# A change to a kernel

A Trainium2 kernel in Tile. Each change is traced through the code before it is run; then its result is given, and at the end why.

## The inputs

From the reference program:

~~~python
kernel_name = 'mk_adj_preln_d2_adj_512_122af1'
def setup_inputs(seed: int = 0):
    np.random.seed(seed)
    _w = jnp.asarray
    def _rec_inputs():
        import jax
        import jax.numpy as jnp
        _gk = jax.random.key(seed)
        x = -0.0002928 + 1 * jax.random.normal(jax.random.fold_in(_gk, 1), (3327, 512), jnp.float32)
        _a = jax.random.bernoulli(jax.random.fold_in(_gk, 2), 0.00480914, (3327, 3327))
        _a = jnp.logical_or(_a, jnp.swapaxes(_a, -1, -2))
        _a = jnp.logical_or(_a, jnp.eye(3327, dtype=bool))
        _af = _a.astype(jnp.float32)
        _af = _af * jax.random.uniform(jax.random.fold_in(_gk, 3), (3327, 3327), jnp.float32, 0.05, 5.41998)
        adj = _af
        return x, adj
    x, adj = _rec_inputs()
    def _L0_gnn_setup():
        import jax, jax.numpy as jnp
        import numpy as np
        N = 8192
        D = 512
        key = jax.random.key(seed)
        ks = jax.random.split(key, 6)
        s = 1.0 / np.sqrt(D)
        return {'x': jax.random.normal(ks[0], (N, D), jnp.float32), 'spatial_encoding': jax.random.normal(ks[1], (N, N), jnp.float32), 'edge_encoding': jax.random.normal(ks[2], (N, N), jnp.float32), 'Wq': jax.random.normal(ks[3], (D, D), jnp.float32) * s, 'bq': jnp.zeros((D,), jnp.float32), 'Wk': jax.random.normal(ks[4], (D, D), jnp.float32) * s, 'bk': jnp.zeros((D,), jnp.float32), 'Wv': jax.random.normal(ks[5], (D, D), jnp.float32) * s, 'bv': jnp.zeros((D,), jnp.float32)}
    _L0_gnn_all = _L0_gnn_setup()
    _L0_gnn_in = {k: v for k, v in _L0_gnn_all.items() if k in ('Wq', 'bq', 'Wk', 'bk', 'Wv', 'bv', )}
    del _L0_gnn_all
    def _L1_gnn_setup():
        import jax, jax.numpy as jnp
        import numpy as np
        N = 4096
        D_IN = 512
        D_OUT = 512
        key = jax.random.key(seed)
        k1, k2, k3 = jax.random.split(key, 3)
        X = jax.random.normal(k1, (N, D_IN), dtype=jnp.float32)
        A = jax.random.uniform(k2, (N, N), dtype=jnp.float32)
        W = jax.random.normal(k3, (D_OUT, D_IN), dtype=jnp.float32) * (1.0 / np.sqrt(D_IN))
        return {'X': X, 'A': A, 'W': W}
    _L1_gnn_all = _L1_gnn_setup()
    _L1_gnn_in = {k: v for k, v in _L1_gnn_all.items() if k in ('W', )}
    del _L1_gnn_all
    return {
        "x": x,
        "adj": adj,
        "L0_gnn_Wq": _L0_gnn_in["Wq"],
        "L0_gnn_bq": _L0_gnn_in["bq"],
        "L0_gnn_Wk": _L0_gnn_in["Wk"],
        "L0_gnn_bk": _L0_gnn_in["bk"],
        "L0_gnn_Wv": _L0_gnn_in["Wv"],
        "L0_gnn_bv": _L0_gnn_in["bv"],
        "L1_gnn_W": _L1_gnn_in["W"],
    }
~~~

## The kernel

This version passes the check below. Parts that the changes do not touch are left out, as marked.

~~~python
import itertools
import math
from contextlib import ExitStack, contextmanager
import concourse.bass as bass
import concourse.tile as tile
from concourse import mybir
from concourse.masks import make_identity
from concourse._compat import with_exitstack
F32 = mybir.dt.float32
AF = mybir.ActivationFunctionType
ALU = mybir.AluOpType
AX = mybir.AxisListType
P = 128
BW = 512
# ... lines 15 to 17 left out
ORDER = ("p5", "p1", "p6", "p7", "p2", "p3", "p4")
B_OF = {"p1": "B11", "p2": "B21", "p3": "B22", "p4": "T4", "p5": "T1", "p6": "T2", "p7": "T3"}
A_OF = {"p1": "A11", "p2": "A12", "p3": "S4", "p4": "A22", "p5": "S1", "p6": "S2", "p7": "S3"}
SUMS = ("S3", "S1", "S2", "S4")
HALF = 13
PAIRS = 6
STRIPS = (0, 14)
HT = (7, 6)
H = tuple(n * P for n in HT)
Q = tuple(n * P // 2 for n in HT)
# ... lines 28 to 41 left out
):
    nc = tc.nc
    N = out.shape[0]
    NP, D = x.shape
    DC = D // P
    NT = NP // P
    scale = 1.0 / math.sqrt(D)
    E = D // 2
# ... lines 50 to 56 left out
    banks = ctx.enter_context(tc.tile_pool(name="banks", bufs=1, space=bass.MemoryType.PSUM))
    def large(k, shape, name):
        return arena.tile(shape, F32, name=name, tag=f"large{k}")
    def mid(k, shape, name):
        return arena.tile(shape, F32, name=name, tag=f"mid{k}")
    def half(k, shape, name):
        return arena.tile(shape, F32, name=name, tag=f"half{k}")
    def bank(k, name):
        return banks.tile([P, BW], F32, name=name, tag=f"bank{k}")
    def ring(*slots):
        turn = itertools.cycle(slots)
        def take(shape, name):
            kind, k = next(turn)
            return kind(k, shape, name)
        return take
    @contextmanager
    def in_order(*engines):
        traced = nc.cur_bb.bb.instructions
        before = traced[-1]
        yield
        begin = next(k for k in reversed(range(len(traced))) if traced[k] is before) + 1
        last = {}
        for ins in traced[begin:]:
            if ins.engine in engines:
                if ins.engine in last:
                    tc.add_manual_dep(ins, last[ins.engine].name,
                                      mybir.DependencyInfo(mybir.DependencyClass.NoSync, mybir.DependencyReason.DATA),
                                      reason="in_order")
                last[ins.engine] = ins
    const = ctx.enter_context(tc.tile_pool(name="const", bufs=1))
    dram = ctx.enter_context(tc.tile_pool(name="dram", bufs=1, space=bass.MemoryType.DRAM))
    small = ctx.enter_context(tc.tile_pool(name="small", bufs=4))
    ident = const.tile([P, P], F32, name="ident")
    make_identity(nc, ident)
    mhalf = const.tile([P, 1], F32, name="mhalf")
    nc.vector.memset(mhalf, -0.5)
    ones = const.tile([P, 1], F32, name="ones")
    nc.vector.memset(ones, 1.0)
    pad = const.tile([P, 1], F32, name="pad")
    nc.vector.memset(pad, 0.0)
    if N < NP:
        nc.gpsimd.affine_select(pad, pad, pattern=[[0, 1]], compare_op=ALU.is_gt, fill=-1000.0,
                                base=N - (NT - 1) * P, channel_multiplier=-1)
    padding = const.tile([P, 1], F32, name="padding")
    nc.vector.tensor_scalar(padding, pad, -1e-3, None, op0=ALU.mult)
    bq_sb = const.tile([P, DC], F32, name="bq_sb")
    nc.sync.dma_start(bq_sb, bq)
    tot = const.tile([P, NT], F32, name="tot")
    E_AT = {"A12": 0, "A22": 1, "A11": 2, "S1": 3, "S3": 4, "S2": 5, "S4": 6}
    qd = dram.tile([P, DC, NP], F32, name="qd")
    pd = [[dram.tile([P, len(E_AT), H[s]], F32, name=f"p{s}_{t}") for t in range(HALF)] for s in range(2)]
    sumd = [[dram.tile([P, len(SUMS), H[s]], F32, name=f"sum{s}_{t}") for t in range(HALF)] for s in range(2)]
    totd = dram.tile([1, NP], F32, name="totd")
    x1d = [dram.tile([P, D], F32, name=f"x1d{i}") for i in range(NT)]
    rowd = [[dram.tile([P, D], F32, name=f"row{g}_{i}") for i in range(NT)] for g in range(3)]
    t2d = [[dram.tile([P, 4, P], F32, name=f"t2{g}_{t}") for t in range(PAIRS + 1)] for g in range(3)]
# ... lines 113 to 120 left out
        yield nc.vector.tensor_sub(b[7], b[2], b[5])
    def diagonal(a, r0, c0):
        lo, hi = max(r0, c0), min(r0 + P, c0 + a.shape[-1])
        return (slice(lo - c0, hi - c0), ident[:, lo - r0 : hi - r0]) if lo < hi else None
    def norm(src):
        st = small.tile([P, 6], F32, name="st")
        nc.vector.bn_stats(st, src)
        mv = small.tile([P, 2], F32, name="mv")
        nc.vector.bn_aggr(mv, st)
        ve = small.tile([P, 1], F32, name="ve")
# ... lines 131 to 139 stand in the diff
    B = {"m1": 0, "p2": 2, "p3": 3, "p5": 4, "p6": 5, "p7": 6, "p4": 7}
    hp = [large(k, [P, 7, 2, n * P], f"hp{k}") for k, (_, n) in enumerate(PACKS)]
    def h_of(t, product, c):
        k = next(k for k, (a, n) in enumerate(PACKS) if a <= t < a + n)
        o = (t - PACKS[k][0]) * P
        return hp[k][:, A[product], c, o : o + P]
    def psum_ring(*ks):
        turn = itertools.cycle(ks)
        return lambda name: bank(next(turn), name)
    x_bank, y_bank, z_bank, tp_bank = psum_ring(0, 1), psum_ring(2, 3), psum_ring(4, 5), psum_ring(6, 7)
    class Chain:
        before = None
        def __init__(self, product, first, more, last):
            X, Y, Z = x_bank("X"), y_bank("Y"), z_bank("Z")
            product(Y, "m1", True)
            first(0, Y, -1)
            product(Z, "p5", True)
            first(3, Z, -1)
            product(X, "p2", True)
            more(0, X)
            product(Y, "p6", False)
            first(1, Y, -1)
            Chain.finish()
            product(Z, "p3", False)
            more(1, Z)
            product(Y, "p7", False)
            more(3, Y)
            def rest():
                product(Y, "p4", False)
                first(2, Y, 1)
                last()
            Chain.before = rest
        @staticmethod
        def finish():
            if Chain.before:
                Chain.before()
            Chain.before = None
    x_ring = ring(*((mid, k) for k in range(10, 15)), (half, 13), (half, 14))
    n_ring = ring(*((mid, k) for k in range(4)))
    def load_x(i, queue=nc.sync):
        xt = x_ring([P, D], "xt")
        queue.dma_start(xt, x[i * P : (i + 1) * P])
        return xt
    order = [(k, t + y * HALF) for k in TURN for t in range(PACKS[k][0], sum(PACKS[k])) for y in range(2)]
    first = {i: load_x(i, nc.scalar) for _, i in order[:6]}
    def blocks(slots, name):
        return [b[:, k] for b in (half(j, [P, 2, 2, E], name) for j in slots) for k in range(2)]
    w_q, w_k = ([half(k, [P, 2, D], name) for k in slots] for name, slots in (("wq", (0, 1)), ("wk", (2, 3))))
# ... lines 188 to 191 left out
    u = const.tile([P, DC], F32, name="u")
    ps = [bank(k, "mm") for k in range(DC)]
# ... lines 194 to 197 left out
    for r in range(DC):
        for z in range(2):
            nc.scalar.mul(M[2 * (r // 2) + z][:, r % 2], ps[r][:, z * E : (z + 1) * E], scale)
    pu = bank(4, "pu")
    for r in range(DC):
        for c in range(DC):
            nc.tensor.matmul(pu[:, r : r + 1], w_k[c // 2][:, c % 2, r * P : (r + 1) * P], bq_sb[:, c : c + 1],
                             start=c == 0, stop=c == DC - 1)
    nc.vector.tensor_scalar(u, pu[:, :DC], scale, None, op0=ALU.mult)
    for _ in four_differences(M):
        pass
    nc.scalar.mul(M[0], M[0], -1.0)
    def h_transposed(k):
# ... lines 211 to 219 stand in the diff
                nc.tensor.transpose(pt[:, c], ht[:, c * P : (c + 1) * P], ident)
            w = slice((i % HALF - a) * P, (i % HALF - a + 1) * P)
            if i < HALF:
                nc.scalar.copy(hp[k][:, 0:2, :, w], pt.rearrange("p (a c) e -> p a c e", a=2))
            else:
                nc.scalar.copy(hp[k][:, 2, :, w], pt[:, 2:4])
                nc.vector.tensor_add(hp[k][:, 3, :, w], hp[k][:, 2, :, w], pt[:, 0:2])
                nc.vector.tensor_add(hp[k][:, 5, :, w], hp[k][:, 0, :, w], pt[:, 0:2])
        nc.vector.tensor_add(hp[k][:, 4], hp[k][:, 3], hp[k][:, 0])
        nc.vector.tensor_add(hp[k][:, 6], hp[k][:, 1], hp[k][:, 4])
    def project_q(k):
        a, n = PACKS[k]
        w = n * P
        qs = [half(8 + j, [P, 2, BW], "qs") for j in range(4)]
        def chain(o):
# ... lines 235 to 238 left out
            def first(j, ps, sign):
                d = 2 * (j % 2) + o
                nc.scalar.activation(qs[j][:, o, :w], ps[:, :w], AF.Identity, bias=u[:, d : d + 1], scale=float(sign))
            def more(j, ps):
                nc.vector.tensor_add(qs[j][:, o, :w], qs[j][:, o, :w], ps[:, :w])
            def last():
                if o == 1:
                    for j in range(4):
                        y, z = divmod(j, 2)
                        i = (y * HALF + a) * P
                        nc.gpsimd.dma_start(qd[:, 2 * z : 2 * z + 2, i : i + w], qs[j][:, :, :w])
            Chain(product, first, more, last)
# ... lines 251 to 253 left out
    for k, then in itertools.zip_longest(TURN, TURN[1:]):
        if then is not None:
# ... lines 256 to 258 left out
    g_rings = ring(*((mid, k) for k in range(4))), ring(*((mid, k) for k in range(4, 8)))
    o_ring = ring((mid, 8), (mid, 9))
    e_ring = ring((mid, 10), (mid, 11))
    acc_ring = ring((mid, 13), (mid, 14))
    q_slots = ((0, 14, 1, 2, 3, 4, 5, 6), (7, 14, 8, 9, 10, 11, 12, 13))
    def queries(n):
        s, q = groups[n]
        wd = Q[s]
# ... lines 267 to 272 left out
    def more_queries(n, qt):
        wd = Q[groups[n][0]]
        qt += [half(k, [P, 2, Q[0]], "qt")[:, :, :wd] for k in q_slots[n % 2][4:]]
        for _ in four_differences(qt):
# ... lines 277 to 279 left out
    def adjacency(s, q, t):
        wd, c = Q[s], q * Q[s]
        g = [take([P, 2, Q[0]], f"g{k}")[:, :, :wd] for k, take in enumerate(g_rings)]
        for k in range(2):
            r0, c0 = (k * HALF + t) * P, STRIPS[s] * P
# ... lines 285 to 287 left out
    class Pair:
        def __init__(self, n, t):
            self.n, self.t = n, t
            self.s, self.q = groups[n]
            self.wd, self.c = Q[self.s], self.q * Q[self.s]
            self.g = adjacency(self.s, self.q, t)
        def to(self, dst):
            return dst[self.s][self.t][:, :, self.c : self.c + self.wd]
        def sum_of_adjacency(self, m):
            g, t, s = self.g, self.t, self.s
            if m == 0:
                self.o = o_ring([P, 2, Q[0]], "o")[:, :, : self.wd]
# ... lines 300 to 302 left out
            for k, y in parts:
                d = diagonal(o, (k * HALF + t) * P, STRIPS[s] * P + y * H[s] + self.c)
                if d:
                    nc.vector.tensor_add(o[:, d[0]], o[:, d[0]], d[1])
            if m == 1:
                nc.gpsimd.dma_start(self.to(sumd)[:, 0:2], self.o)
        def multiply(self, qt):
            wd, g = self.wd, self.g
            a = [g[0][:, 0], g[0][:, 1], g[1][:, 0], g[1][:, 1]]
            def product(ps, name, start):
                for k in range(2):
                    nc.tensor.matmul(ps[:, :wd], h_of(self.t, name, k), qt[B[name]][:, k], start=start and k == 0,
                                     stop=k == 1, skip_group_check=True)
            def first(n, ps, sign):
                nc.vector.scalar_tensor_tensor(a[n], a[n], 2.0, ps[:, :wd], op0=ALU.mult,
                                               op1=ALU.add if sign > 0 else ALU.subtract)
                if n == 2:
                    nc.scalar.activation(g[1], g[1], AF.Exp, **({"bias": pad} if self.t == HALF - 1 else {}))
                    nc.gpsimd.dma_start(self.to(pd)[:, 0:2], g[1])
                beside[{0: 0, 3: 1, 1: 3, 2: 4}[n]]()
            def more(n, ps):
                nc.vector.tensor_add(a[n], a[n], ps[:, :wd])
                if n == 1:
                    nc.scalar.activation(g[0], g[0], AF.Exp)
                beside[{0: 2, 1: 5, 3: 6}[n]]()
            Chain(product, first, more, lambda: None)
        def s3(self):
            self.e = e_ring([P, 2, Q[0]], "e")[:, :, : self.wd]
            nc.vector.tensor_add(self.e[:, 0], self.g[0][:, 0], self.g[0][:, 1])
        def s1(self):
            s1 = self.g[0][:, 1]
            nc.vector.tensor_add(s1, s1, self.g[1][:, 1])
            nc.gpsimd.dma_start(self.to(pd)[:, 2:4], self.g[0])
        def s2(self):
# ... lines 337 to 345 stand in the diff
            if self.t == 0 and m == 0:
                Pair.acc = acc_ring([P, 2, Q[0]], "acc")[:, :, : self.wd]
            acc, new = Pair.acc, self.last if m else self.g[0][:, 1]
            if self.t == 0:
# ... lines 350 to 370 stand in the diff
            pairs[k] = Pair(*steps[k])
    def beside_of(k):
        def on(j, what, *args):
            if 0 <= j < len(steps):
                getattr(pairs[j], what)(*args)
        def difference():
            if k < len(steps) and steps[k][1] >= 6:
                next(more_of, None)
        return (
            lambda: (on(k - 2, "s4"), on(k - 2, "gather", 0)),
            lambda: (on(k - 1, "s3"), on(k - 2, "gather", 1)),
            lambda: on(k + 1, "sum_of_adjacency", 0),
            lambda: on(k + 1, "sum_of_adjacency", 1),
            lambda: (on(k - 2, "total", 0), difference()),
            lambda: (on(k - 2, "total", 1), on(k - 1, "s1")),
            lambda: on(k - 1, "s2"),
        )
    coming = queries(0)
    for _ in more_queries(0, coming):
# ... lines 390 to 392 left out
    for m in range(2):
        pairs[0].sum_of_adjacency(m)
    more_of = iter(())
    with in_order(*(e.engine for e in (nc.vector, nc.tensor, nc.gpsimd, nc.sync))):
        for k, (n, t) in enumerate(steps):
            if t == 0:
                qt = coming
            fetch(k + 2)
            if t == 2 and n + 1 < len(groups):
                coming = queries(n + 1)
                more_of = more_queries(n + 1, coming)
            beside = beside_of(k)
            pairs[k].multiply(qt)
        k = len(steps)
        beside = beside_of(k)
# ... lines 408 to 419 stand in the diff
            nc.vector.tensor_sub(other, tot[:, NT - 2 : NT - 1], tot[:, NT - 1 :])
            nc.vector.scalar_tensor_tensor(tot[:, NT - 1 :], other, padding, tot[:, NT - 1 :], op0=ALU.mult, op1=ALU.add)
        within = small.tile([P, NT], F32, name="within")
        nc.vector.tensor_scalar(within, tot, SMALL, None, op0=ALU.is_ge)
        good = small.tile([P, NT], F32, name="good")
        nc.vector.scalar_tensor_tensor(good, tot, LARGE, within, op0=ALU.is_le, op1=ALU.mult)
        most = small.tile([P, 2], F32, name="most")
        nc.vector.tensor_reduce(most[:, 0:1], tot, axis=AX.X, op=ALU.max)
        nc.vector.tensor_reduce(most[:, 1:2], tot, axis=AX.X, op=ALU.min)
        ps = bank(ROLE["p8"], "p8")
# ... lines 430 to 436 stand in the diff
        nc.vector.scalar_tensor_tensor(one[:, 3:4], one[:, 2:3], RATIO, one[:, 1:2], op0=ALU.mult, op1=ALU.is_ge)
        nc.vector.scalar_tensor_tensor(one[:, 3:4], one[:, 0:1], NT * P - 0.5, one[:, 3:4], op0=ALU.is_ge, op1=ALU.mult)
        nc.vector.tensor_scalar(bad, one[:, 3:4], 0.5, None, op0=ALU.is_lt)
    sd = const.tile([P, NT], F32, name="sd")
    rs = const.tile([P, NT], F32, name="rs")
    def weights(src):
        w = [half(k, [P, 2, D], "w") for k in (12, 13)]
# ... lines 444 to 458 stand in the diff
    def other_weights():
        wv_w1.append(weights(w1T))
    parts = {}
    def view(k, j):
        if k not in parts:
            n = PACKS[k][1]
            parts[k] = large(k, [P, n, 4, Q[0]], f"part{k}")
        return parts[k][:, j]
    def turns(*views):
        turn = itertools.cycle(views)
# ... lines 469 to 475 stand in the diff
        free = [view(k, j)[:, 2 * m : 2 * m + 2] for k, j in ((2, 2), (3, 0), (3, 1), (3, 2)) for m in range(2)]
        free = [f.rearrange("p a w -> p (a w)") for f in free] + [mid(k, [P, H[0]], f"ct{k}") for k in range(10)]
        for s in range(2):
# ... lines 479 to 485 stand in the diff
    out_ring = ring((half, 12), (half, 13), *spare[3:])
    xr_last = ring(*((half, k) for k in (4, 5, 6, 7)), (mid, 10), (mid, 11))
    out_last = ring((half, 12), (half, 13), *spare[2:], (half, 14))
    def left(g, s, what, t):
        js = [HALF - 1] if t is None else [t, t + PAIRS]
        a = a_ring().rearrange("p a w -> p (a w)")[:, : len(js) * H[s]].rearrange("p (k w) -> p k w", k=len(js))
        for k, j in enumerate(js):
            if g == 0:
                nc.sync.dma_start(a[:, k], pd[s][j][:, E_AT[what], :])
                continue
            if what in SUMS:
                nc.sync.dma_start(a[:, k], sumd[s][j][:, SUMS.index(what), :])
                continue
            y, z = int(what[1]) - 1, int(what[2]) - 1
            r0, c0 = (z * HALF + j) * P, STRIPS[s] * P + y * H[s]
            nc.sync.dma_start(a[:, k], adjT[r0 : r0 + P, c0 : c0 + H[s]])
            d = diagonal(a[:, k], r0, c0)
# ... lines 503 to 505 left out
    class Right:
        def __init__(self, g, r, t):
            self.g, self.r = g, r
            self.its = (HALF - 1,) if t is None else (t, t + PAIRS)
            self.n = len(self.its)
            self.t2 = t2d[g][PAIRS if t is None else t]
        def rows(self, dst, h, z):
            for k, i in enumerate(self.its):
                src = rowd[self.g][h * HALF + i]
                nc.sync.dma_start(dst[:, k], src if z is None else src[:, z * E : (z + 1) * E])
        def load(self):
            n, r = self.n, self.r
            self.b = b_ring([P, 8, P], "b")
            self.own = self.b[:, 0 : 2 * n].rearrange("p (k z) e -> p k (z e)", k=n)
            if r in ("p5", "p6"):
                self.two = r_ring([P, 2, D], "rows")[:, :n]
                self.rows(self.two, 0, None)
            if r in ("p7", "p4"):
                self.one = r_ring([P, 2, E], "rows")[:, :n]
                if r == "p7":
                    self.rows(self.one, 1, 1)
                else:
                    nc.sync.dma_start(self.one, self.t2[:, 0 : 2 * n].rearrange("p (k z) e -> p k (z e)", k=n))
            if r != "p5":
                self.rows(self.own, *{"p1": (0, 0), "p6": (1, 1), "p7": (0, 1), "p2": (1, 0), "p3": (1, 1), "p4": (1, 0)}[r])
        def make(self):
            own, r = self.own, self.r
# ... lines 533 to 543 left out
    class Step:
        def __init__(self, g, r, s, t, right):
            self.g, self.r, self.s, self.t, self.right = g, r, s, t, right
        def load(self):
            self.a = left(self.g, self.s, A_OF[self.r], self.t)
        def sums(self):
            if self.t is None:
                return
            self.o = o_ring3()[:, :, : Q[self.s]]
            four_sums(self.o, self.a.rearrange("p k y w -> p (k y) w"))
        def multiply(self, ps):
            a, b, w = self.a, self.right.b, Q[self.s]
            if self.t is None:
                for k, (y, z) in enumerate(((0, 0), (0, 1), (1, 0), (1, 1))):
                    nc.tensor.matmul(ps[("p2", "p3", "p4", "p8")[k]][:, :w], b[:, z], a[:, 0, y],
                                     start=k == 3, stop=True)
                return
            o = self.o
            for r, i, m in (
                ("p1", 0, a[:, 0, 0]), ("p6", 5, o[:, 2]), ("p7", 6, o[:, 0]), ("p5", 4, o[:, 1]),
                ("p2", 2, a[:, 1, 0]), ("p3", 3, o[:, 3]), ("p4", 7, a[:, 1, 1]),
            ):
                nc.tensor.matmul(ps[r][:, :w], b[:, i], m, start=self.t == 0,
                                 stop=self.t == PAIRS - 1 and r in ("p1", "p5", "p6", "p7"))
    def gather(ct, r, s, ps):
        hw, qw = H[s], Q[s]
        def region(y, z):
            return [ct[y][2 * z + k] for k in range(2)]
        place = {"p5": (1, 1), "p1": (0, 0)}.get(r)
        if place:
            to = region(*place)
        else:
            to = [cts["to"][k][:, :hw] for k in range(2)]
        p = {k: v[:, :qw] for k, v in ps.items()}
        lo, hi = slice(0, qw), slice(qw, hw)
        r11, r12, r21, r22 = region(0, 0), region(0, 1), region(1, 0), region(1, 1)
        def settle(w):
            for k in range(2):
                if r == "p6":
                    nc.vector.tensor_sub(r12[k][:, w], to[k][:, w], r11[k][:, w])
                elif r == "p7":
                    nc.vector.tensor_add(r21[k][:, w], to[k][:, w], r12[k][:, w])
                    nc.vector.tensor_sub(r12[k][:, w], r22[k][:, w], r12[k][:, w])
                    nc.vector.tensor_sub(r22[k][:, w], r21[k][:, w], r22[k][:, w])
                elif not place:
                    into = {"p2": r11, "p3": r12, "p4": r21}[r]
                    nc.vector.tensor_add(into[k][:, w], into[k][:, w], to[k][:, w])
        c11, c12, c21, c22 = to[0][:, lo], to[1][:, lo], to[0][:, hi], to[1][:, hi]
        nc.scalar.copy(c11, p["p1"])
        nc.vector.tensor_sub(c22, p["p6"], c11)
        nc.vector.tensor_add(c21, c22, p["p7"])
        nc.vector.tensor_sub(c12, c22, p["p5"])
        nc.vector.tensor_sub(c22, c21, p["p5"])
        nc.vector.tensor_add(c11, c11, p["p2"])
        nc.vector.tensor_sub(c12, p["p3"], c12)
        if r == "p4" and s == 1:
# ... lines 600 to 665 stand in the diff
        o = (out_ring if spot is None else out_last)([P, D], "r")
        nc.scalar.activation(o[:, c0:c1], pt[:, c0:c1], AF.Relu, scale=sd[:, i : i + 1])
        nc.vector.tensor_add(o[:, c0:c1], o[:, c0:c1], xr[:, c0:c1])
        store(out[i * P : i * P + n, c0:c1], o[:n, c0:c1], n)
    every = (*range(PAIRS), None)
    rights = {(g, r, t): Right(g, r, t) for g in range(3) for r in ORDER for t in every}
    steps = [Step(g, r, s, t, rights[g, r, t]) for g in range(3) for r in ORDER for s in range(2) for t in every]
    between = {}
    def number_of(g, r, s, t):
        return ((g * len(ORDER) + r) * 2 + s) * len(every) + t
    def at(k, what, *args):
        between.setdefault(k, []).append((what, args))
    early = []
    for g in range(3):
        for n, r in enumerate(ORDER):
# ... lines 681 to 737 stand in the diff
def general_kernel(
    ctx: ExitStack,
    tc: tile.TileContext,
    x: bass.AP,
    adj: bass.AP,
    adjT: bass.AP,
    wq: bass.AP,
    wk: bass.AP,
    wvT: bass.AP,
    bq: bass.AP,
    bv: bass.AP,
    w1T: bass.AP,
    out: bass.AP,
):
    nc = tc.nc
    N, D = x.shape
    DC = D // P
    NT = (N + P - 1) // P
    NB = (N + BW - 1) // BW
    TB = BW // P
    scale = 1.0 / math.sqrt(D)
    def rows(i):
        return min(P, N - i * P)
    def width(b):
        return min(BW, N - b * BW)
    def tiles_of(b):
        return range(b * TB, min(NT, (b + 1) * TB))
# ... lines 765 to 767 left out
    def load(dst, src, n):
        for a, z in pieces(n):
            nc.sync.dma_start(dst[a:z], src[a:z])
    def store(dst, src, n):
        for a, z in pieces(n):
            nc.gpsimd.dma_start(dst[a:z], src[a:z])
    const = ctx.enter_context(tc.tile_pool(name="const", bufs=1))
    held = ctx.enter_context(tc.tile_pool(name="held", bufs=1))
    work = ctx.enter_context(tc.tile_pool(name="work", bufs=2))
    psum = ctx.enter_context(tc.tile_pool(name="psum", bufs=2, space=bass.MemoryType.PSUM))
    dram = ctx.enter_context(tc.tile_pool(name="dram", bufs=1, space=bass.MemoryType.DRAM))
# ... lines 779 to 786 left out
    def h1(i):
        b, t = divmod(i, TB)
        return qh[b][: rows(i), :, t * P : (t + 1) * P]
    x1d = [dram.tile([rows(i), D], F32, name=f"x1d{i}") for i in range(NT)]
    def layernorm(dst, src, n):
        st = work.tile([P, 6], F32, name="st")
        nc.vector.bn_stats(st[:n], src)
        mv = work.tile([P, 2], F32, name="mv")
# ... lines 795 to 797 left out
        rstd = work.tile([P, 1], F32, name="rstd")
        nc.gpsimd.tensor_tensor(rstd[:n], ve[:n], mhalf[:n], op=ALU.pow)
        nc.vector.tensor_scalar(dst, src, mv[:n, 0:1], rstd[:n], op0=ALU.subtract, op1=ALU.mult)
    with tc.tile_pool(name="kv", bufs=1) as kv:
        hT = [kv.tile([P, DC, width(b)], F32, name=f"hT{b}") for b in range(NB)]
        v = [kv.tile([P, D], F32, name=f"v{i}") for i in range(NT)]
        with tc.tile_pool(name="proj", bufs=1) as proj:
            def load_x(i):
                xt = proj.tile([P, D], F32, name="xt", bufs=4)
# ... lines 807 to 815 left out
            bv_sb = proj.tile([P, D], F32, name="bv_sb")
# ... lines 817 to 832 left out
            def h_transposed(b):
                for i in tiles_of(b):
                    n, t = rows(i), i % TB
                    xt = first[i] if b == 0 else load_x(i)
# ... lines 837 to 841 left out
            def project(b):
                wd = width(b)
# ... lines 844 to 866 left out
        S = {}
        def scores(i):
# ... lines 869 to 872 left out
            for c in range(NB):
                wd = width(c)
# ... lines 875 to 877 left out
            xt = work.tile([P, D], F32, name="xr")
            load(xt[:n], x[i * P : i * P + n], n)
            for c in range(NB):
                wd = width(c)
# ... lines 882 to 889 left out
            sums = work.tile([P, NB], F32, name="sums")
            for c in range(NB):
                wd = width(c)
                nc.scalar.activation(ch[c][:n, :wd], ch[c][:n, :wd], AF.Exp, bias=nmx[:n],
                                     accum_out=sums[:n, c : c + 1])
            tot = work.tile([P, 1], F32, name="tot")
            nc.vector.reduce_sum(tot[:n], sums[:n], axis=AX.X)
            rs = work.tile([P, 1], F32, name="rs")
# ... lines 898 to 913 left out
        def attend(i):
            n = rows(i)
            _, xt, rs = S[i]
# ... lines 917 to 937 left out
    with tc.tile_pool(name="conv", bufs=1) as conv:
# ... lines 939 to 941 left out
        dg = [conv.tile([P, 1], F32, name=f"dg{i}") for i in range(NT)]
        sd = [conv.tile([P, 1], F32, name=f"sd{i}") for i in range(NT)]
        def chunk(j, b, diagonal):
            m, wd = rows(j), width(b)
# ... lines 946 to 957 left out
        def temp(b, axt):
# ... lines 959 to 965 left out
        waiting = None
        for b in range(NB):
            wd = width(b)
            acc = [psum.tile([P, BW], F32, name="mm", bufs=4) for _ in range(DC)]
            for j in range(NT):
# ... lines 971 to 975 left out
                if j == 1 and waiting:
                    temp(*waiting)
# ... lines 978 to 982 left out
        for b in range(NB):
            its = tiles_of(b)
            acc = [psum.tile([P, D], F32, name="mm", bufs=4) for _ in its]
            res = []
            for i in its:
                xr = conv.tile([P, D], F32, name="x1", bufs=8)
                load(xr, x1d[i], rows(i))
                res.append(xr)
            for j in range(NT):
# ... lines 992 to 997 left out
                if j == 1 and waiting:
                    temp(*waiting)
# ... lines 1000 to 1006 left out
def kernel(x, adj, L0_gnn_Wq, L0_gnn_bq, L0_gnn_Wk, L0_gnn_bk, L0_gnn_Wv, L0_gnn_bv, L1_gnn_W):
# ... lines 1008 to 1035 left out
    for name, a in ins.items():
        arrays[f"in_{name}_dram"] = a
        args.append(nc.dram_tensor(f"in_{name}_dram", a.shape, mybir.dt.from_np(a.dtype), kind="ExternalInput").ap())
    out = nc.dram_tensor("out_dram", x.shape, F32, kind="ExternalOutput").ap()
    with tile.TileContext(nc) as tc:
        with tc.tile_pool(name="flag", bufs=1) as flag:
# ... lines 1042 to 1048 left out
~~~

## The check

Each version is built for the chip and then run in the instruction-level simulator with its race detector on. The run must end, and the outputs must be finite and agree with the reference within bounds. A version can fail by a data race, a semaphore race, a deadlock, NaN or inf, wrong values, a read of memory that it has not written, or a refusal by the build. The simulator fills memory that was never written with NaN and refuses most reads of bytes that still belong to an earlier tile. Tile gives a tile its slot at its first write; tiles of one tag take their slots in the order in which the code first writes them, while other ready work may be reordered; a deadlock over slots is found when the kernel is built. The race detector takes semaphore waits and drains, with what follows from them, as order. Queue order serves between TensorE's matmuls and transposes, except in the row-tile case below; on another engine it does not order a compute instruction's write after an earlier compute instruction's read, whatever the distance. It also counts as data races, when nothing orders them, two engines on one PSUM bank and 32-partition quadrant, reads included; two matmuls from different row tiles of one tiling mode into one bank and quadrant; and two Pool instructions in which different Q7 cores both read or both write the same 16 partitions, the cores being counted from each operand's start partition. A wait on an engine's compute instruction covers its earlier compute instructions. Most reads of SBUF or PSUM bytes last written under another tensor's name are refused, padding included.

## Change 1, to the kernel above

~~~diff
--- before.py
+++ after.py
@@ -131,9 +131,11 @@
         nc.vector.tensor_scalar(ve, mv[:, 1:2], EPS, None, op0=ALU.add)
         rstd = small.tile([P, 1], F32, name="rstd")
         nc.gpsimd.tensor_tensor(rstd, ve, mhalf, op=ALU.pow)
-        nb = small.tile([P, 1], F32, name="nb")
-        nc.vector.scalar_tensor_tensor(nb, mv[:, 0:1], -1.0, rstd, op0=ALU.mult, op1=ALU.mult)
-        return rstd, nb
+        def bias():
+            nb = small.tile([P, 1], F32, name="nb")
+            nc.vector.scalar_tensor_tensor(nb, mv[:, 0:1], -1.0, rstd, op0=ALU.mult, op1=ALU.mult)
+            return nb
+        return rstd, bias
     PACKS = ((0, 4), (4, 3), (7, 3), (10, 3))
     TURN = (1, 2, 0, 3)
     A = {"m1": 0, "p2": 1, "p4": 2, "p5": 3, "p6": 4, "p7": 5, "p3": 6}
@@ -211,9 +213,9 @@
         a, n = PACKS[k]
         for _, i in (o for o in order if o[0] == k):
             xt = first.pop(i) if i in first else load_x(i)
-            rstd, nb = norm(xt)
+            rstd, bias = norm(xt)
             ht = n_ring([P, D], "ht")
-            nc.scalar.activation(ht, xt, AF.Relu, bias=nb, scale=rstd)
+            nc.scalar.activation(ht, xt, AF.Relu, bias=bias(), scale=rstd)
             nc.gpsimd.dma_start(rowd[0][i], ht)
             pt = tp_bank("tp").rearrange("p (c e) -> p c e", c=DC)
             for c in range(DC):
@@ -337,9 +339,7 @@
             nc.vector.tensor_add(self.e[:, 1], self.g[0][:, 0], self.g[0][:, 1])
             nc.gpsimd.dma_start(self.to(pd)[:, 4:6], self.e)
         def s4(self):
-            if self.t % 2 == 0:
-                Pair.fours = mid(12, [P, 2, Q[0]], "s4")
-            self.last = Pair.fours[:, self.t % 2, : self.wd]
+            self.last = fours[:, self.t % 2, : self.wd]
             nc.vector.tensor_add(self.last, self.e[:, 1], self.g[1][:, 0])
             nc.gpsimd.dma_start(self.to(pd)[:, 6], self.last)
         def gather(self, m):
@@ -350,21 +350,20 @@
                 nc.scalar.copy(acc[:, m], new)
             else:
                 nc.vector.tensor_add(acc[:, m], acc[:, m], new)
-        def total(self, m):
+        def total(self, m, own=None):
             if self.t < HALF - 1:
                 return
-            acc, ps = Pair.acc, tp_bank("tot")
+            acc, ps = Pair.acc, own or tp_bank("tot")
             nc.tensor.matmul(ps[:1, : self.wd], ones, acc[:, m], start=True, stop=True)
+            row = acc[:1, m]
             if m == 0:
-                Pair.second = ps
-                return
-            lower, upper = acc[:1, 0], acc[:1, 1]
-            nc.vector.tensor_copy(upper, Pair.second[:1, : self.wd])
-            nc.vector.tensor_sub(lower, ps[:1, : self.wd], upper)
-            c0 = STRIPS[self.s] * P
-            dst = totd[:, c0 : c0 + 2 * H[self.s]].rearrange("o (y w) -> o y w", y=2)
-            nc.gpsimd.dma_start(dst[:, :, self.c : self.c + self.wd], acc[:1])
+                nc.vector.tensor_copy(row, ps[:1, : self.wd])
+            else:
+                nc.vector.tensor_sub(row, ps[:1, : self.wd], acc[:1, 0])
+            c0 = (STRIPS[self.s] + (1 - m) * HT[self.s]) * P + self.c
+            nc.gpsimd.dma_start(totd[:, c0 : c0 + self.wd], row)
     pairs = {}
+    fours = mid(12, [P, 2, Q[0]], "s4")
     steps = [(n, t) for n in range(len(groups)) for t in range(HALF)]
     def fetch(k):
         if k < len(steps):
@@ -408,12 +407,17 @@
         for what in beside[:2]:
             what()
         Chain.finish()
-        for what in (*beside[5:], *beside_of(k + 1)):
+        for what in (*beside[5:], *beside_of(k + 1)[:2]):
             what()
-    nc.sync.dma_start(tot, totd[0].rearrange("(i p) -> p i", p=P))
+    def totals():
+        for m in range(2):
+            pairs[len(steps_of_scores) - 1].total(m, bank(ROLE["p8"], "tot"))
+        nc.sync.dma_start(tot, totd[0].rearrange("(i p) -> p i", p=P))
+    steps_of_scores = steps
     ROLE = {"p1": 0, "p6": 2, "p7": 4, "p5": 6, "p2": 7, "p3": 1, "p4": 5, "p8": 3}
     def seven():
         return {r: bank(ROLE[r], r) for r in ("p1", "p6", "p7", "p5", "p2", "p3", "p4")}
+    verdict = []
     def judge():
         if N < NP:
             other = small.tile([P, 1], F32, name="other")
@@ -430,7 +434,9 @@
         nc.tensor.matmul(ps[:1, :NT], ones, good, start=True, stop=True)
         for k in range(2):
             nc.tensor.transpose(ps[:1, (k + 1) * P : (k + 2) * P], most[:, k : k + 1], ident)
-        one = small.tile([1, 4], F32, name="one")
+        verdict.append(ps)
+    def judged():
+        ps, one = verdict[0], small.tile([1, 4], F32, name="one")
         nc.vector.reduce_sum(one[:, 0:1], ps[:1, :NT], axis=AX.X)
         nc.vector.tensor_reduce(one[:, 1:2], ps[:1, P : 2 * P], axis=AX.X, op=ALU.max)
         nc.vector.tensor_reduce(one[:, 2:3], ps[:1, 2 * P : 3 * P], axis=AX.X, op=ALU.min)
@@ -444,15 +450,19 @@
         for c in range(DC):
             nc.sync.dma_start(w[c // 2][:, c % 2], src[c * P : (c + 1) * P])
         return [w[c // 2][:, c % 2] for c in range(DC)]
+    mh = const.tile([P, NT], F32, name="mh")
+    nc.vector.memset(mh, -0.5)
+    dg = const.tile([P, NT], F32, name="dg")
+    bvs = []
     def prepare():
         wv_w1.append(weights(wvT))
-        nc.vector.reciprocal(rs, tot)
+        bvs.append(half(11, [P, D], "bv_sb"))
+        nc.sync.dma_start(bvs[0], bass.AP(tensor=bv.tensor, offset=bv.offset, ap=[[0, P], [1, D]]))
         LD = adjT.shape[1]
-        dg = const.tile([P, NT], F32, name="dg")
         with nc.allow_non_contiguous_dma(reason="the diagonal, once"):
             nc.sync.dma_start(dg, bass.AP(tensor=adjT.tensor, offset=adjT.offset, ap=[[LD + 1, P], [P * (LD + 1), NT]]))
-        mh = const.tile([P, NT], F32, name="mh")
-        nc.vector.memset(mh, -0.5)
+    def prepared():
+        nc.vector.reciprocal(rs, tot)
         nc.vector.tensor_scalar(dg, dg, 1.0, None, op0=ALU.add)
         nc.gpsimd.tensor_tensor(sd, dg, mh, op=ALU.pow)
     wv_w1 = []
@@ -469,7 +479,7 @@
         return lambda: view(*next(turn))
     a_ring = turns((0, 0), (0, 1), (0, 2), (0, 3), (1, 0))
     o_ring3 = turns((1, 1), (1, 2), (2, 0))
-    b_ring = ring(*((half, k) for k in (0, 1, 2, 3, 8, 9, 10, 11)))
+    b_ring = ring(*((half, k) for k in (0, 1, 2, 3, 8, 9, 10)))
     r_ring = ring(*((half, k) for k in (4, 5, 6, 7)))
     cts = {}
     def set_up():
@@ -479,7 +489,7 @@
             cts[s] = [[free.pop()[:, : H[s]] for d in range(DC)] for y in range(2)]
         cts["to"] = [free.pop() for k in range(2)]
     spare = [(mid, k) for k in range(10, 15)]
-    job_ring = ring(*spare[3:], (half, 14))
+    job_ring = ring(*spare[2:], (half, 14))
     h_ring = ring(*spare[:2])
     ts_ring = ring(*spare[:3])
     xr_ring = ring(*spare[:3], (half, 14))
@@ -600,66 +610,61 @@
             settle(lo)
         nc.vector.tensor_add(c21, c21, p["p4"])
         nc.vector.tensor_add(c22, c22, p["p8"])
-        if r == "p4" and s == 1:
-            settle(hi)
-        else:
-            settle(slice(0, hw))
+        return lambda: settle(hi if r == "p4" and s == 1 else slice(0, hw))
     def where(i):
         s = int(i >= STRIPS[1])
         return (s, *divmod(i - STRIPS[s], HT[s]))
     class Job:
-        def __init__(self, s, j):
-            self.s, self.j = s, j
+        def __init__(self, k, s, j):
+            self.k, self.s, self.j = k, s, j
         def load(self):
-            s, j, w, c0 = self.s, self.j, H[self.s], STRIPS[self.s] * P
-            self.s1, *self.a = (job_ring([P, H[0]], "job")[:, :w] for _ in range(3))
-            nc.sync.dma_start(self.s1, sumd[s][j][:, 1])
-            for k in range(2):
-                r0 = (k * HALF + j) * P
-                nc.sync.dma_start(self.a[k], adjT[r0 : r0 + P, c0 : c0 + w])
+            s, j, w = self.s, self.j, H[self.s]
+            self.a, self.b = (job_ring([P, H[0]], "job")[:, :w] for _ in range(2))
+            r0, c0 = (self.k * HALF + j) * P, STRIPS[s] * P
+            nc.sync.dma_start(self.a, sumd[s][j][:, 1 + self.k])
+            nc.sync.dma_start(self.b, adjT[r0 : r0 + P, c0 : c0 + w])
+            self.d = diagonal(self.b, r0, c0)
         def make(self):
-            before = self.s1
-            for k, a in enumerate(self.a):
-                nc.vector.tensor_add(a, a, before)
-                d = diagonal(a, (k * HALF + self.j) * P, STRIPS[self.s] * P)
-                if d:
-                    nc.vector.tensor_add(a[:, d[0]], a[:, d[0]], d[1])
-                nc.gpsimd.dma_start(sumd[self.s][self.j][:, 2 + k], a)
-                before = a
+            nc.vector.tensor_add(self.a, self.a, self.b)
+            if self.d:
+                nc.vector.tensor_add(self.a[:, self.d[0]], self.a[:, self.d[0]], self.d[1])
+            nc.gpsimd.dma_start(sumd[self.s][self.j][:, 2 + self.k], self.a)
     def times_weights(i, w):
         s, y, k = where(i)
         ps = bank(ROLE["p8"], "p8")
         for d in range(DC):
             nc.tensor.matmul(ps, cts[s][y][d][:, k * P : (k + 1) * P], w[d], start=d == 0, stop=d == DC - 1)
         return ps
-    attended = []
+    xts = {}
+    def attend_load(i):
+        xts[i] = view(2, 1).rearrange("p a w -> p (a w)")[:, len(xts) % 3 * D :][:, :D]
+        nc.scalar.dma_start(xts[i], x[i * P : (i + 1) * P])
     def attend(i):
-        if not attended:
-            bv_sb = mid(12, [P, D], "bv_sb")
-            nc.sync.dma_start(bv_sb, bass.AP(tensor=bv.tensor, offset=bv.offset, ap=[[0, P], [1, D]]))
-            attended.append(bv_sb)
-        xt = view(2, 1).rearrange("p a w -> p (a w)")[:, len(attended) % 3 * D :][:, :D]
-        attended.append(i)
-        nc.sync.dma_start(xt, x[i * P : (i + 1) * P])
-        ps = times_weights(i, wv_w1[0])
+        xt, ps = xts[i], times_weights(i, wv_w1[0])
         nc.vector.scalar_tensor_tensor(xt, ps, rs[:, i : i + 1], xt, op0=ALU.mult, op1=ALU.add)
-        nc.vector.tensor_add(xt, xt, attended[0])
+        nc.vector.tensor_add(xt, xt, bvs[0])
         nc.gpsimd.dma_start(x1d[i], xt)
-        rstd, nb = norm(xt)
+        normed[i] = norm(xt)
+    def attended(i):
         h1 = h_ring([P, D], "h1")
-        nc.scalar.activation(h1, xt, AF.Relu, bias=nb, scale=rstd)
+        nc.scalar.activation(h1, xts[i], AF.Relu, bias=normed[i][1](), scale=normed[i][0])
         nc.gpsimd.dma_start(rowd[1][i], h1)
+    normed = {}
     def temp(i):
         ps = times_weights(i, wv_w1[1])
         ts = ts_ring([P, D], "ts")
         nc.scalar.mul(ts, ps, sd[:, i : i + 1])
         nc.gpsimd.dma_start(rowd[2][i], ts)
+    xrs = {}
+    def finish_load(i, z=(0, 1), spot=None):
+        c0, c1 = z[0] * E, (z[-1] + 1) * E
+        xrs[i] = (xr_ring if spot is None else xr_last)([P, D], "xr")
+        nc.scalar.dma_start(xrs[i][:, c0:c1], x1d[i][:, c0:c1])
     def finish(i, z=(0, 1), spot=None):
         s, y, k = where(i)
         n = min(P, N - i * P)
         c0, c1 = z[0] * E, (z[-1] + 1) * E
-        xr = (xr_ring if spot is None else xr_last)([P, D], "xr")
-        nc.sync.dma_start(xr[:, c0:c1], x1d[i][:, c0:c1])
+        xr = xrs[i]
         pt = bank(ROLE["p8"] if spot is None else spot, "pt")
         for d in range(c0 // P, c1 // P):
             nc.tensor.transpose(pt[:, d * P : (d + 1) * P], cts[s][y][d][:, k * P : (k + 1) * P], ident)
@@ -681,57 +686,79 @@
             for t, e in enumerate(every):
                 k = number_of(g, n, 0, t)
                 rh = rights[g, r, e]
-                lead = 3 if n == 0 else 7
-                for what, when in ((rh.load, k - lead), (rh.make, k - 2 if n == 0 else k - 4)):
+                lead, make = (3, 2) if g and n == 0 else (5, 3)
+                for what, when in ((rh.load, k - lead), (rh.make, k - make)):
                     if when < 0:
                         early.append(what)
                     else:
                         at(when, what)
-    for g, what in ((0, attend), (1, temp), (2, finish)):
-        for t, i in {2: 0, 3: 1, 4: 2, 5: 3}.items():
-            at(number_of(g, 5, 1, t), what, i)
-        for t, i in enumerate((4, 5, 6, 14, 15, 16)):
-            at(number_of(g, 6, 0, t), what, i)
-        for t, its in {1: (7,), 2: (8, 9), 3: (10,), 4: (11, 12), 5: (13,)}.items():
-            for i in its:
-                at(number_of(g, 6, 1, t), what, i)
-        if g < 2:
-            for k, i in enumerate((*range(20, 26), *range(17, 20))):
-                at(number_of(g + 1, 0, 0, 0) + 2 * k, what, i)
-    for t, i in enumerate((17, 18, 19)):
-        at(number_of(2, 6, 1, t), finish, i)
-    for t, i in enumerate(range(20, NT)):
-        at(number_of(2, 4, 0, t), finish, i, (1,))
-    at(number_of(0, 0, 0, 1), prepare)
-    at(number_of(0, 0, 1, 1), judge)
-    at(number_of(1, 1, 0, 4), other_weights)
-    jobs = [Job(s, j) for s in range(2) for j in range(HALF)]
-    k0, k1 = number_of(0, 0, 0, 4), number_of(1, 1, 1, 2)
+    jobs = [Job(k, s, j) for k in range(2) for s in range(2) for j in range(HALF)]
+    k0, k1 = number_of(0, 0, 1, 0), number_of(1, 5, 0, 0) - 4
     for n, job in enumerate(jobs):
         k = k0 + n * (k1 - k0) // len(jobs)
         at(k, job.load)
         at(k + 2, job.make)
-    for k in range(2):
+    def rows(g, k, i, *z):
+        if g == 0:
+            at(k - 1, attend_load, i)
+            at(k, attend, i)
+            at(k + 1, attended, i)
+        elif g == 1:
+            at(k, temp, i)
+        else:
+            at(k - 1, finish_load, i, *z)
+            at(k, finish, i, *z)
+    for g in range(3):
+        for t, i in {2: 0, 3: 1, 4: 2, 5: 3}.items():
+            rows(g, number_of(g, 5, 1, t), i)
+        for t, i in enumerate((4, 5, 6, 14, 15, 16)):
+            rows(g, number_of(g, 6, 0, t), i)
+        for t, its in {1: (7,), 2: (8, 9), 3: (10,), 4: (11, 12), 5: (13,)}.items():
+            for i in its:
+                rows(g, number_of(g, 6, 1, t), i)
+        if g < 2:
+            for k, i in enumerate((*range(20, 26), *range(17, 20))):
+                rows(g, number_of(g + 1, 0, 0, 0) + 2 * k, i)
+    for t, i in enumerate((17, 18, 19)):
+        rows(2, number_of(2, 6, 1, t), i)
+    for t, i in enumerate(range(20, NT)):
+        rows(2, number_of(2, 4, 0, t), i, (1,))
+    for k, what in ((1, totals), (2, prepare), (6, prepared), (8, judge), (9, judged)):
+        at(k, what)
+    at(number_of(1, 1, 0, 4), other_weights)
+    for k in range(3):
         steps[k].load()
     for what in early:
         what()
-    steps[0].sums()
-    for k, step in enumerate(steps):
-        if k + 2 < len(steps):
-            steps[k + 2].load()
-        if k + 1 < len(steps):
-            steps[k + 1].sums()
+    for k in range(2):
+        steps[k].sums()
+    banks_of = {}
+    def run(k):
+        step = steps[k]
+        if k + 3 < len(steps):
+            steps[k + 3].load()
         if step.t == 0:
-            ps = seven()
+            banks_of.update(seven())
         if not cts:
             set_up()
         if step.t is None:
-            ps["p8"] = bank(ROLE["p8"], "p8")
-        step.multiply(ps)
-        if step.t is None:
-            gather(cts[step.s], step.r, step.s, ps)
+            banks_of["p8"] = bank(ROLE["p8"], "p8")
+        step.multiply(banks_of)
+        rest = gather(cts[step.s], step.r, step.s, banks_of) if step.t is None else None
+        if k + 2 < len(steps):
+            steps[k + 2].sums()
+        if rest:
+            rest()
         for what, args in between.get(k, ()):
             what(*args)
+    last = number_of(2, 6, 1, 0)
+    with in_order(*(e.engine for e in (nc.vector, nc.tensor, nc.gpsimd, nc.scalar, nc.sync))):
+        for k in range(last):
+            run(k)
+    for k in range(last, len(steps)):
+        run(k)
+    for i in range(20, NT):
+        finish_load(i, (0,), True)
     for n, i in enumerate(range(20, NT)):
         finish(i, (0,), (0, 2, 4, 6, 7, 1)[n])
 @with_exitstack
~~~

### Trace

1. The diff, hunk by hunk.
 - `norm` returns a closure `bias`, which forms `nb` when called; `h_transposed` calls it at once.
 - `s4` uses one tile `fours` (tag mid12) for all pairs.
 - `total` handles each half by itself: row `acc[:1, m]`, one DMA each to `totd`, optional bank `own`.
 - The tail of the score loop drops the last pair's totals; `totals` runs later, in bank 3.
 - `judge` is split from `judged`; `prepare` from `prepared`; `bv_sb` moves to half11; `b_ring` drops to 7 slots.
 - `job_ring` is mid12, 13, 14 and half14; a `Job` does one sum with two tiles.
 - `gather` returns its settling as a lambda.
 - `attend` and `finish` are split into load, work and, for `attend`, `attended`.
 - Leads become 5/3 or 3/2; left loads run three steps ahead, sums two; most steps run inside `in_order`, scalar included.

2. `total` values. Previously y=1 received the m=0 product and y=0 received m=1 minus m=0. Now m=0 writes `row = acc[:1, 0]` to column `(STRIPS + HT) * P + c`, which is y=1; m=1 writes `ps - acc[:1, 0]` to y=0. Does overwriting `acc[:1, 0]` spoil the m=1 product? That matmul reads `acc[:, 1]` only. Values agree, and all 3328 columns are covered.

3. The last pair. At k=78, `beside[5:]` gives s1 and s2 of pair 77, and `beside_of(79)[:2]` gives s4, gather 0 and gather 1 of pair 77. Then `totals` at conv step 1 calls `pairs[77].total`. `steps` is rebound later, but `steps_of_scores` keeps the old list. The `on` lambdas that read `steps` have all run by then. Its `acc` lies in mid13 or mid14; the next user of those is a job, first at step 7. `set_up` takes only mid0 to mid9. Closed.

4. Bank 3. `totals` uses it at step 1, p8 at step 6, `judge` and `judged` at steps 8 and 9, p8 again at 13. Could another tile of tag bank3 be written between 8 and 9? Step 9 has t=2, allocates no p8, and the first `attend` is at number_of(0,5,1,2)=79. Rows from 79 on use bank 3 after the step's own gather. `seven()` uses banks 0, 2, 4, 6, 7, 1, 5. No two live tiles meet.

5. `fours`. mid12 is earlier an `x_ring` slot whose readers come before. s4 of t=12 and of the next t=0 both use half 0; the gather of t=12 is traced in its own step, so the next write follows it, and the outgoing DMA is a tracked read. mid12 is then free for jobs from step 7; `bv_sb` no longer wants it.

6. `b_ring` with 7 slots. Each r makes 7 rights, so right t of the next r takes the slot of right t of this one. With base b, right t is last read by `multiply` at b+7+t. The next load is at b+14+t-5 = b+9+t, or b+11+t at a new g. So t=0: read at 7, reload at 9; t=6: 13 and 15. No load is traced before its slot's last reader. half11 is held by `bv_sb` from step 2 until row 19 at step 114, and no ring takes it.

7. `r_ring`, 4 slots: load at k-5, make at k-3, the fourth next load at k-1. Early order is load0, make0, load1, make1, load2, make2, load3, load4; make3 and load5 fall at step 0, make3 registered first. Closed.

8. Left buffers. Five views: step k's is overwritten by the load of k+5 in run(k+2), after multiply(k). `o_ring3`: step k's sums are made in run(k-2) and overwritten at the earliest by those of k+3 in run(k+1). Both are later than the reads.

9. `xts` has three 512-column slices in `view(2, 1)`, 1536 of 1792 columns. Densest stretch, B=98: row 7 loads at B-7 (slice 1), rows 8 and 9 at B-6 (slices 2, 0), row 10 at B-5 (slice 1). Row 7's `attended` is also at B-5. Which comes first? Row 7's three entries are registered before row 10's, so `attended(7)` precedes. Rows 11 and 12 load at B-4 after `attended(8)` and `attended(9)`; 13 at B-3 after `attended(10)`. `small` has 4 buffers and at most two norms stay open.

10. Do rights of the next g read rows in time? p5 right t reads rows t and t+6 at B-3+t. Row 7 is stored at B-5 and read at B-2; row 11 is stored at B-2 and read at B+2; row 12 at B-2 and B+3. Row 19 is stored at B+17; the first right to read the second half is p6, whose loads start at 28-5, B+23. No reader precedes its writer.

11. Jobs: 52, from k0=7 to k1=168-4=164, about three steps apart, each loading at k and making at k+2. Job k=0 forms S2 from index 1, job k=1 forms S4 from index 2, 26 jobs later. The last loads at 7+153=160 and makes at 162. S4 is first loaded for step 168 at run(165); S2 for step 126 at run(123), when the k=0 jobs (last load 82) are over. `ts_ring` starts at 177, after the jobs leave mid12.

12. `finish`. `xr_ring` order at (2,6,1): 17, then 7, 18, then 8, 9, 19, then 10, in slots 0,1,2,3,0,1,2. Row 17 finishes at t=0 before 9 loads at t=1; row 7 finishes at t=1 before 19 loads. The tail takes six `xr_last` slots for six rows, and `finish` reads only columns `c0:c1`, those it loaded.

13. The deferred settle. `rest()` runs after the sums and before `between`, so row work sees settled `cts`. It reads no PSUM, and the sums use other views. p5 at step B+13 overwrites cts[1][1] d=2,3, after row 25 at B+10.

14. `in_order` adds scalar. Edges follow trace order, and the slot waits found above all point to earlier traced instructions, so no cycle forms. The scalar queue now issues DMAs from HBM to SBUF, legal for that queue: the Trainium skill's DMA page names ACT as an HWDGE issuer.

15. Operands: `tensor_copy` and `tensor_sub` into `row` take one PSUM input each, within the limit the Trainium skill's PSUM page gives. `rs`, `dg`, `sd` and `bvs` are written at steps 2 to 6, before step 79.

16. No fault was found. The riskiest access is the reload of an `xts` slice at the same step as the previous row's `attended`; the registration order in `rows` closes it. Lines left out, such as `make`, keep some doubt. The forecast is a pass.

Verdict before the run: it passes the check (chance of passing: 81 in 100).

### Result

The version passed the check. It also gave the right result on a Trainium2 chip.

## Why change 1 passed

A near version deadlocked:

~~~text
DeadlockException: Deadlock detected!
Tile tot_3726 (needed by I-3727, InstMatmult from kernel.py::357) is waiting for a slot of tag 'bank3' of pool 'banks' (bufs=1); all of that tag's slots are held by tot_3724.
If the tiles on a line above must be live at the same time, raise bufs= for their tag or give some of them another tag.
  line 1069, in kernel: with tile.TileContext(nc) as tc:
~~~

From that version to this one:

~~~diff
--- before.py
+++ after.py
@@ -356,13 +356,11 @@
             acc, ps = Pair.acc, own or tp_bank("tot")
             nc.tensor.matmul(ps[:1, : self.wd], ones, acc[:, m], start=True, stop=True)
+            row = acc[:1, m]
             if m == 0:
-                Pair.second = ps
-                return
-            lower, upper = acc[:1, 0], acc[:1, 1]
-            nc.vector.tensor_copy(upper, Pair.second[:1, : self.wd])
-            nc.vector.tensor_sub(lower, ps[:1, : self.wd], upper)
-            c0 = STRIPS[self.s] * P
-            dst = totd[:, c0 : c0 + 2 * H[self.s]].rearrange("o (y w) -> o y w", y=2)
-            nc.gpsimd.dma_start(dst[:, :, self.c : self.c + self.wd], acc[:1])
+                nc.vector.tensor_copy(row, ps[:1, : self.wd])
+            else:
+                nc.vector.tensor_sub(row, ps[:1, : self.wd], acc[:1, 0])
+            c0 = (STRIPS[self.s] + (1 - m) * HT[self.s]) * P + self.c
+            nc.gpsimd.dma_start(totd[:, c0 : c0 + self.wd], row)
     pairs = {}
     fours = mid(12, [P, 2, Q[0]], "s4")
~~~

The place that could break is `totals`, which takes `bank(ROLE["p8"], "tot")` twice: two tiles of tag `bank3`, in a pool with `bufs=1`. The second matmul cannot get its slot until every reader of the first tile is done.

The passing version closes this in the m=0 call: `nc.vector.tensor_copy(row, ps[:1, : self.wd])` is issued right after the first matmul. It writes `acc[:1, 0]`, which the m=1 matmul does not read, so the first tile is released first.

In the near version the m=0 call stored `Pair.second = ps` and returned. Its only reader, `nc.vector.tensor_copy(upper, Pair.second[:1, : self.wd])`, came after the m=1 matmul, and `upper` is `acc[:1, 1]`, which that matmul reads through `acc[:, m]`. So the matmul waited for the slot and the copy had to follow the matmul. The message names exactly this: `tot_3726`, needed by an `InstMatmult`, waits for `bank3`, held by `tot_3724`. The message prints no edges; the write-after-read edge that closes the cycle is read from the code.

The kernel before the change kept both tiles live but drew them from `tp_bank`, which alternates banks 6 and 7. The rule comes from the message and the code.

The trace in hindsight. Step 2 shows the new order of copy and product, and step 4 the users of bank 3, but neither tests the two `tot` tiles inside `totals` against one slot, which is the real risk. Step 3 is false in "At k=78", "pair 77", `beside_of(79)` and `pairs[77]`: `groups` is not printed, but `Q` is half of `H`, so two strips of two parts give 4 × 13 = 52 steps, last pair 51; its conclusion stands. The other recounted numbers hold: 79, 114, 7 slots, 160, 162, 177. The result settles step 14's claim that no cycle forms, and step 16's doubt over left-out lines.

To carry over. When a change moves two tiles that were live together from alternating banks to one tag with `bufs=1`, check that the last reader of the first tile can run before the first write of the second, counting what that reader overwrites.
